# A change to a kernel

A Trainium2 kernel in Tile for eight cores. Each change is traced through the code before it is run; then its result is given, and at the end why.

## The inputs

From the reference program:

~~~python
kernel_name = 'mk_decoder_postln_d1_seqx_r8_0b9aef'
~~~

The reference program's inputs, by name, type and shape, before any split over the cores:

~~~text
x: bfloat16 [16, 256, 128]
ctx_1024: bfloat16 [16, 1601, 128]
L0_attn_Wr: bfloat16 [128, 128]
L0_attn_Wk: bfloat16 [128, 128]
L0_attn_Wv: bfloat16 [128, 128]
L0_attn_Wo: bfloat16 [128, 128]
L0_attn_decay: bfloat16 [128]
L0_attn_ln_w: bfloat16 [128]
L0_xattn_Wq: bfloat16 [128, 1024]
L0_xattn_bq: bfloat16 [1024]
L0_xattn_Wk: bfloat16 [128, 1024]
L0_xattn_bk: bfloat16 [1024]
L0_xattn_Wv: bfloat16 [128, 1024]
L0_xattn_bv: bfloat16 [1024]
L0_xattn_Wo: bfloat16 [1024, 128]
L0_xattn_bo: bfloat16 [128]
L0_ffn_Wr: bfloat16 [128, 8]
L0_ffn_W1: bfloat16 [8, 128, 512]
L0_ffn_W2: bfloat16 [8, 512, 128]
~~~

## The kernel

This version passes the check below.

~~~python
import ml_dtypes
import numpy as np
from concourse import mybir
import concourse.bass as bass
AF = mybir.ActivationFunctionType
OP = mybir.AluOpType
AX = mybir.AxisListType
BF = mybir.dt.bfloat16
F32 = mybir.dt.float32
U32 = mybir.dt.uint32
I32 = mybir.dt.int32
PSUM = bass.MemoryType.PSUM
P = 128
NU = 4
NCH = 13
H = 16
E = 8
LK = 1601
GROUPS = [list(range(8))]
DEN_MIN = 1e-25
DEN_MAX = 1e25
def input_shard_spec():
    return {}
def kernel(tc, ins, outs):
    nc = tc.nc
    out = outs[0]
    ident_np = np.eye(P, dtype=np.float32)
    bf_np = np.concatenate([ident_np, np.triu(np.ones((P, P), np.float32), 1)], axis=1).astype(ml_dtypes.bfloat16)
    consts_np = np.concatenate([ident_np, np.tile(np.arange(E, dtype=np.float32)[None], (P, 1))], axis=1)
    lower_np = np.repeat((np.arange(8)[None, :] < np.arange(8)[:, None]).astype(np.float32), E, axis=1)
    bf_d = nc.inline_tensor(bf_np, name="bf_tab")
    consts_d = nc.inline_tensor(consts_np, name="consts_tab")
    lower_d = nc.inline_tensor(lower_np, name="lower_tab")
    from contextlib import ExitStack
    with ExitStack() as es:
        sb = es.enter_context(tc.tile_pool(name="sb", bufs=1))
        wk = es.enter_context(tc.tile_pool(name="wk", bufs=2))
        ep = es.enter_context(tc.tile_pool(name="ep", bufs=19))
        hp = es.enter_context(tc.tile_pool(name="hp", bufs=4))
        psS = es.enter_context(tc.tile_pool(name="psS", bufs=2, space=PSUM))
        psO = es.enter_context(tc.tile_pool(name="psO", bufs=1, space=PSUM))
        psM = es.enter_context(tc.tile_pool(name="psM", bufs=3, space=PSUM))
        pid = nc.sync.partition_id()
        cvec = sb.tile([P, 2], BF, name="cvec")
        nc.sync.dma_start(out=cvec[:, 0:1], in_=ins["L0_attn_decay"][:].rearrange("(p o) -> p o", o=1))
        wa = sb.tile([P, 4, P], BF, name="wa")
        bfc = sb.tile([P, 2 * P], BF, name="bfc")
        nc.scalar.dma_start(out=wa[:, 0, :], in_=ins["L0_attn_Wk"][:, :])
        nc.scalar.dma_start(out=wa[:, 1, :], in_=ins["L0_attn_Wv"][:, :])
        nc.scalar.dma_start(out=wa[:, 2, :], in_=ins["L0_attn_Wr"][:, :])
        nc.scalar.dma_start(out=bfc[:], in_=bf_d[:, :])
        pid = nc.sync.partition_id()
        xs = sb.tile([P, NU, P], BF, name="xs")
        def load_x(b):
            nc.sync.dma_start(
                out=xs[:, 2 * b:2 * b + 2, :],
                in_=ins["x"][bass.ds(pid + 8 * b, 1), :, :].rearrange("o (u p) d -> p (o u) d", p=P),
            )
        cn = []
        for b in range(2):
            t = sb.tile([P, NCH, P], BF, name=f"cn{b}")
            nc.gpsimd.memset(t[64:128, 12, :], 0.0)
            cn.append(t)
        def load_ctx(b):
            nc.sync.dma_start(
                out=cn[b][:, 0:12, :],
                in_=ins["ctx_1024"][bass.ds(pid + 8 * b, 1), 0:1536, :].rearrange("o (p j) d -> p (o j) d", j=12),
            )
            nc.sync.dma_start(
                out=cn[b][0:65, 12, :],
                in_=ins["ctx_1024"][bass.ds(pid + 8 * b, 1), 1536:1601, :].rearrange("o p d -> p (o d)"),
            )
        wq = sb.tile([P, 1024], BF, name="wq")
        wkk = sb.tile([P, 1024], BF, name="wkk")
        wv = sb.tile([P, 1024], BF, name="wv")
        wo = sb.tile([P, 8, P], BF, name="wo")
        bqv = sb.tile([P, 16], BF, name="bqv")
        bo = sb.tile([1, P], BF, name="bo")
        wr = sb.tile([P, E], BF, name="wr")
        consts = sb.tile([P, P + E], F32, name="consts")
        lower = sb.tile([P, 64], F32, name="lower")
        w1 = sb.tile([P, E, 512], BF, name="w1")
        w2 = sb.tile([P, E, 4, P], BF, name="w2")
        load_x(0)
        nc.sync.dma_start(out=wa[:, 3, :], in_=ins["L0_attn_Wo"][:, :])
        nc.sync.dma_start(out=wq[:], in_=ins["L0_xattn_Wq"][:, :])
        nc.sync.dma_start(out=wkk[:], in_=ins["L0_xattn_Wk"][:, :])
        nc.sync.dma_start(out=cvec[:, 1:2], in_=ins["L0_attn_ln_w"][:].rearrange("(p o) -> p o", o=1))
        load_ctx(0)
        with nc.allow_non_contiguous_dma(reason="bias columns"):
            nc.sync.dma_start(out=bqv[:, 0:8], in_=ins["L0_xattn_bq"][:].rearrange("(c p) -> p c", p=P))
        nc.sync.dma_start(out=wv[:], in_=ins["L0_xattn_Wv"][:, :])
        load_x(1)
        load_ctx(1)
        nc.sync.dma_start(out=wo[:], in_=ins["L0_xattn_Wo"][:, :].rearrange("(c p) d -> p c d", p=P))
        with nc.allow_non_contiguous_dma(reason="bias columns"):
            nc.sync.dma_start(out=bqv[:, 8:16], in_=ins["L0_xattn_bv"][:].rearrange("(c p) -> p c", p=P))
        nc.sync.dma_start(out=bo[:], in_=ins["L0_xattn_bo"][:].rearrange("(o p) -> o p", o=1))
        nc.sync.dma_start(out=wr[:], in_=ins["L0_ffn_Wr"][:, :])
        nc.sync.dma_start(out=consts[:], in_=consts_d[:, :])
        nc.sync.dma_start(out=lower[:], in_=lower_d[bass.ds(pid, 1), :].to_broadcast([P, 64]))
        nc.sync.dma_start(out=w1[:], in_=ins["L0_ffn_W1"][:, :, :].rearrange("e d f -> d e f"))
        nc.sync.dma_start(out=w2[:], in_=ins["L0_ffn_W2"][:, :, :].rearrange("e (p c) d -> p e c d", c=4))
        identb = bfc[:, 0:P]
        ub = bfc[:, P:2 * P]
        identf = consts[:, 0:P]
        iota8 = consts[:, P:P + E]
        warm = sb.tile([P, 1], F32, name="warm")
        nc.vector.memset(warm[:], 0.0)
        nc.scalar.activation(warm[:], warm[:], AF.Tanh)
        onesb = sb.tile([P, P], BF, name="onesb")
        nc.vector.memset(onesb[:], 1.0)
        wkB = sb.tile([P, 8, 2, P], BF, name="wkB")
        nc.vector.memset(wkB[0:64, :, 1, :], 0.0)
        nc.vector.memset(wkB[64:128, :, 0, :], 0.0)
        onesf = sb.tile([P, P], F32, name="onesf")
        nc.gpsimd.memset(onesf[:], 1.0)
        meanb = sb.tile([P, 1], BF, name="meanb")
        nc.gpsimd.memset(meanb[:], 1.0 / 128)
        mhalf = sb.tile([P, 4], F32, name="mhalf")
        nc.gpsimd.memset(mhalf[:], -0.5)
        zf = sb.tile([P, 256], F32, name="zf")
        nc.gpsimd.memset(zf[:], 0.0)
        xT = sb.tile([P, NU * P], BF, name="xT")
        def x_turn(b):
            pt = psM.tile([P, 1024], BF, tag="m", name="pt")
            for k in range(2):
                nc.tensor.transpose(pt[:, k * P:(k + 1) * P], xs[:, 2 * b + k, :], identb)
            nc.vector.tensor_copy(xT[:, b * 256:b * 256 + 256], pt[:, 0:256])
        asum = sb.tile([P, 4], F32, name="asum")
        s4 = sb.tile([P, 4], F32, name="s4")
        hs = sb.tile([P, 8], F32, name="hs")
        wq3 = sb.tile([P, 4, P], BF, name="wq3")
        waT = sb.tile([P, 4, P], BF, name="waT")
        def tern_scale(i0, i1):
            nc.vector.tensor_reduce(out=asum[:, i0:i1], in_=wa[:, i0:i1, :], axis=AX.X, op=OP.add, apply_absolute_value=True)
            nc.vector.tensor_scalar(s4[:, i0:i1], asum[:, i0:i1], 1.0 / 128, 1e-5, OP.mult, OP.max)
            nc.vector.tensor_scalar(hs[:, i0:i1], s4[:, i0:i1], 0.5, None, OP.mult)
            nc.vector.tensor_scalar(hs[:, 4 + i0:4 + i1], s4[:, i0:i1], -0.5, None, OP.mult)
        def tern(i):
            neg = wk.tile([P, P], BF, tag="neg", name="neg")
            nc.vector.tensor_scalar(neg[:], wa[:, i, :], hs[:, 4 + i:5 + i], None, OP.is_lt)
            nc.vector.scalar_tensor_tensor(wq3[:, i, :], wa[:, i, :], hs[:, i:i + 1], neg[:], OP.is_gt, OP.subtract)
        def tern_turn(i0, i1):
            pt = psM.tile([P, 1024], BF, tag="m", name="pt")
            for i in range(i0, i1):
                nc.tensor.transpose(pt[:, i * P:(i + 1) * P], wq3[:, i, :], identb)
            return pt
        def tern_put(pt, i0, i1):
            nc.vector.tensor_copy(waT[:, i0:i1, :].rearrange("p a b -> p (a b)"), pt[:, i0 * P:i1 * P])
        dec = sb.tile([P, 1], F32, name="dec")
        decc = sb.tile([P, 1], F32, name="decc")
        dth = sb.tile([P, 1], F32, name="dth")
        gs = sb.tile([P, 256], F32, name="gs")
        nc.vector.memset(gs[:, 0:1], 1e10)
        skv = sb.tile([P, 1], F32, name="skv")
        lnwf = sb.tile([P, 1], F32, name="lnwf")
        sobc = sb.tile([P, P], F32, name="sobc")
        def decay0():
            nc.scalar.activation(dth[:], cvec[:, 0:1], AF.Tanh, scale=0.5)
            nc.vector.tensor_scalar(dec[:], dth[:], 0.5, 0.5, OP.mult, OP.add)
            nc.vector.tensor_scalar(decc[:], dec[:], 1e-7, None, OP.max)
            nc.vector.tensor_tensor_scan(gs[:, 1:P], decc[:].to_broadcast([P, P - 1]), zf[:, 1:P], 1e10, OP.mult, OP.add)
        def decay1():
            nc.vector.tensor_tensor_scan(gs[:, P:256], decc[:].to_broadcast([P, P]), zf[:, 0:P], gs[:, P - 1:P], OP.mult, OP.add)
        zhi = [sb.tile([P, P], BF, name=f"zhi{u}") for u in range(NU)]
        zsq = [sb.tile([P, P], BF, name=f"zsq{u}") for u in range(NU)]
        sts = {}
        def rwkv_mm(u):
            s = slice(u * P, (u + 1) * P)
            pkv = psM.tile([P, 512], F32, tag="m", name="pkv")
            for i in range(3):
                nc.tensor.matmul(pkv[:, i * P:(i + 1) * P], lhsT=waT[:, i, :], rhs=xT[:, s], start=(i == 0), stop=(i == 2))
            return pkv
        def rwkv_ew(u, pkv, mid=None):
            gsl = gs[:, (u % 2) * P:(u % 2 + 1) * P]
            kg = wk.tile([P, P], F32, tag="kg", name="kg")
            nc.vector.scalar_tensor_tensor(kg[:], gsl, 1.0, pkv[:, 0:P], OP.min, OP.mult)
            kv = wk.tile([P, P], F32, tag="kv", name="kv")
            nc.vector.scalar_tensor_tensor(kv[:], pkv[:, P:2 * P], skv[:], kg[:], OP.mult, OP.mult)
            rth = wk.tile([P, P], F32, tag="rth", name="rth")
            nc.scalar.activation(rth[:], pkv[:, 2 * P:3 * P], AF.Tanh, scale=hs[:, 2:3])
            rl = wk.tile([P, P], F32, tag="rl", name="rl")
            nc.scalar.activation(rl[:], rth[:], AF.Identity, scale=lnwf[:], bias=lnwf[:])
            if mid:
                mid()
            st = wk.tile([P, P], F32, tag="st", name="st")
            ini = 0.0 if u % 2 == 0 else sts[u - 1][:, P - 1:P]
            nc.vector.tensor_tensor_scan(st[:], decc[:].to_broadcast([P, P]), kv[:], ini, OP.mult, OP.add)
            sts[u] = st
            zz = wk.tile([P, P], BF, tag="zz", name="zz")
            nc.vector.scalar_tensor_tensor(zz[:], rth[:], 1.0, st[:], OP.add, OP.mult)
            nc.vector.tensor_tensor(zsq[u][:], zz[:], zz[:], OP.mult)
            nc.vector.tensor_tensor(zhi[u][:], rl[:], st[:], OP.mult)
        def rwkv(u):
            rwkv_ew(u, rwkv_mm(u))
        def layernorm(dst, src, tag, mid=None):
            st6 = wk.tile([P, 6], F32, tag="st6", name="st6")
            nc.vector.bn_stats(st6[:], src)
            mv = wk.tile([P, 2], F32, tag="mv", name="mv")
            nc.vector.bn_aggr(mv[:], st6[:])
            rstd = wk.tile([P, 1], F32, tag="rstd", name="rstd")
            ve = wk.tile([P, 1], F32, tag="ve", name="ve")
            nc.vector.tensor_scalar(ve[:], mv[:, 1:2], 1e-5, None, OP.add)
            nc.gpsimd.tensor_tensor(rstd[:], ve[:], mhalf[:, 0:1], OP.pow)
            if mid:
                mid()
            for d in dst:
                nc.vector.tensor_scalar(d, src, mv[:, 0:1], rstd[:], OP.subtract, OP.mult)
        x1 = [sb.tile([P, P], F32, name=f"x1_{u}") for u in range(NU)]
        x1y = [sb.tile([P, P], F32, name=f"x1y_{u}") for u in range(NU)]
        x1T = [sb.tile([P, P], BF, name=f"x1T_{u}") for u in range(NU)]
        x1bs = {}
        def attn_out(u, mid1=None, mid2=None):
            pa = psM.tile([P, 512], F32, tag="m", name="pa")
            nc.tensor.matmul(pa[:, P:P + 1], lhsT=zsq[u][:], rhs=meanb[:], start=True, stop=False)
            nc.tensor.matmul(pa[:, 0:P], lhsT=zhi[u][:], rhs=waT[:, 3, :], start=False, stop=True)
            ms = wk.tile([P, 1], F32, tag="ms", name="ms")
            nc.vector.tensor_scalar(ms[:], pa[:, P:P + 1], 1e-6, None, OP.add)
            rr = wk.tile([P, 1], F32, tag="rr", name="rr")
            nc.gpsimd.tensor_tensor(rr[:], ms[:], mhalf[:, 0:1], OP.pow)
            if mid1:
                mid1()
            t1 = wk.tile([P, P], F32, tag="t1", name="t1")
            nc.vector.scalar_tensor_tensor(t1[:], pa[:, 0:P], rr[:], sobc[:], OP.mult, OP.mult)
            t2 = wk.tile([P, P], F32, tag="t2", name="t2")
            nc.vector.tensor_tensor(t2[:], t1[:], xs[:, u, :], OP.add)
            x1b = wk.tile([P, P], BF, tag="x1b", name="x1b")
            layernorm([x1b[:], x1[u][:]], t2[:], "a", mid2)
            x1bs[u] = x1b
        def attn_turn(u):
            p2 = psM.tile([P, 1024], BF, tag="m", name="p2")
            nc.tensor.transpose(p2[:, 0:P], x1bs[u][:], identb)
            nc.vector.tensor_copy(x1T[u][:], p2[:, 0:P])
        wqT = sb.tile([P, 8, P], BF, name="wqT")
        def wq_turn():
            pt = psS.tile([P, 2048], BF, tag="sc", name="pt")
            for c in range(8):
                nc.tensor.transpose(pt[:, c * P:(c + 1) * P], wq[:, c * P:(c + 1) * P], identb)
            nc.scalar.copy(wqT[:].rearrange("p a b -> p (a b)"), pt[:, 0:1024])
        def wk_turn():
            pt = psS.tile([P, 2048], BF, tag="sc", name="pt")
            for c in range(8):
                nc.tensor.transpose(pt[:, c * P:(c + 1) * P], wkk[:, c * P:(c + 1) * P], identb)
            return pt
        def wk_put(pt, k):
            r = slice(64 * k, 64 * k + 64)
            nc.scalar.copy(wkB[r, :, k, :], pt[r, 0:1024].rearrange("p (a b) -> p a b", a=8))
        aw = sb.tile([P, H, P], BF, name="aw")
        def make_A(c):
            pa4 = psS.tile([P, 1024], F32, tag="sc", name="pa4")
            for k in range(4):
                nc.tensor.matmul(
                    pa4[:, k * 256:(k + 1) * 256], lhsT=wqT[:, c + k, :],
                    rhs=wkB[:, c + k, :, :].rearrange("p a b -> p (a b)"), start=(k % 2 == 0), stop=(k % 2 == 1),
                )
            nc.scalar.copy(aw[:, 2 * c:2 * c + 8, :].rearrange("p a b -> p (a b)"), pa4[:])
        qbias = sb.tile([P, H], F32, name="qbias")
        def make_qbias():
            pb = psM.tile([P, 512], F32, tag="m", name="pb")
            for h in range(H):
                nc.tensor.matmul(pb[:, h:h + 1], lhsT=wkB[:, h // 2, h % 2, :], rhs=bqv[:, h // 2:h // 2 + 1], start=(h == 0), stop=(h == H - 1))
            nc.vector.tensor_copy(qbias[:], pb[:, 0:H])
        cT = [sb.tile([P, NCH * P], BF, name=f"cT{b}") for b in range(2)]
        V = [[sb.tile([P, H, 65], BF, name=f"V{b}_{j}") for j in range(NCH)] for b in range(2)]
        for b in range(2):
            for j in range(NCH):
                if j < 12:
                    nc.gpsimd.memset(V[b][j][:, :, 64], 1.0)
                else:
                    nc.gpsimd.memset(V[b][j][:, :, 64], 0.0)
                    nc.gpsimd.memset(V[b][j][0:65, :, 64], 1.0)
        def ctx_T(b, part, eng):
            j0, j1 = ((0, 7), (7, 13))[part]
            p3 = psM.tile([P, 1024], BF, tag="m", name="p3")
            for j in range(j0, j1):
                nc.tensor.transpose(p3[:, (j - j0) * P:(j - j0 + 1) * P], cn[b][:, j, :], identb)
            if eng == "act":
                nc.scalar.copy(cT[b][:, j0 * P:j1 * P], p3[:, 0:(j1 - j0) * P])
            else:
                nc.vector.tensor_copy(cT[b][:, j0 * P:j1 * P], p3[:, 0:(j1 - j0) * P])
        def v_half(b, j, hh, eng, pool=None, tag="m"):
            pv2 = (pool or psM).tile([P, 512], F32, tag=tag, name="pv2")
            nc.tensor.matmul(pv2[:], lhsT=cT[b][:, j * P:(j + 1) * P], rhs=wv[:, hh * 512:(hh + 1) * 512], start=True, stop=True)
            src = pv2[:].rearrange("p (h d) -> p h d", d=64)
            dst = V[b][j][:, hh * 8:(hh + 1) * 8, 0:64]
            if eng == "act":
                nc.scalar.copy(dst, src)
            else:
                nc.vector.tensor_copy(dst, src)
        ybias = sb.tile([P, P], F32, name="ybias")
        yrow = sb.tile([1, P], F32, name="yrow")
        def make_yrow():
            pby = psM.tile([P, 512], F32, tag="m", name="pby")
            for c in range(8):
                nc.tensor.matmul(pby[0:1, 0:P], lhsT=bqv[:, 8 + c:9 + c], rhs=wo[:, c, :], start=(c == 0), stop=False)
            nc.tensor.matmul(pby[0:1, 0:P], lhsT=onesb[0:1, 0:1], rhs=bo[:], start=False, stop=True)
            nc.vector.tensor_copy(yrow[:], pby[0:1, 0:P])
        def make_ybias():
            pby = psM.tile([P, 512], F32, tag="m", name="pby")
            nc.tensor.matmul(pby[:, 0:P], lhsT=onesf[0:1, :], rhs=yrow[:], start=True, stop=True)
            nc.vector.tensor_copy(ybias[:], pby[:, 0:P])
        def x1_bias(u):
            nc.gpsimd.tensor_tensor(x1y[u][:], x1[u][:], ybias[:], OP.add)
        den = sb.tile([P, NU, H], F32, name="den")
        x2 = [sb.tile([P, P], F32, name=f"x2_{u}") for u in range(NU)]
        oh = [sb.tile([P, E], F32, name=f"oh_{u}") for u in range(NU)]
        ohb = [sb.tile([P, E], BF, name=f"ohb_{u}") for u in range(NU)]
        ptok = [sb.tile([P, 1], F32, name=f"ptok_{u}") for u in range(NU)]
        rnk = [sb.tile([P, E], F32, name=f"rnk_{u}") for u in range(NU)]
        acc = [sb.tile([P, P], F32, name=f"acc_{u}") for u in range(NU)]
        wrf = sb.tile([P, E], F32, name="wrf")
        obs = {}
        def finish_group(u, g, po):
            osb = wk.tile([P, 260], F32, tag="osb", name="osb")
            nc.vector.tensor_copy(osb[:], po[:, 0:260])
            o4 = osb[:].rearrange("p (h d) -> p h d", d=65)
            rd = wk.tile([P, 4], F32, tag="rd", name="rd")
            nc.vector.reciprocal(rd[:], o4[:, :, 64])
            ob = wk.tile([P, 4, 64], BF, tag="ob", name="ob")
            nc.vector.tensor_tensor(ob[:], o4[:, :, 0:64], rd[:].unsqueeze(2).to_broadcast([P, 4, 64]), OP.mult)
            nc.gpsimd.tensor_copy(den[:, u, 4 * g:4 * g + 4], o4[:, :, 64])
            obs[u, g] = ob
        def turn_group(u, g):
            ob = obs.pop((u, g))
            p4 = psM.tile([P, 1024], BF, tag="m", name="p4")
            for k in range(2):
                nc.tensor.transpose(p4[:, k * P:(k + 1) * P], ob[:, 2 * k:2 * k + 2, :].rearrange("p a b -> p (a b)"), identb)
            nc.vector.tensor_copy(OTs[u][:, 2 * g:2 * g + 2, :].rearrange("p a b -> p (a b)"), p4[:, 0:2 * P])
        qTs, OTs, xTbs = {}, {}, {}
        def qgroup(u, g):
            if g == 0:
                qTs[u] = wk.tile([P, H, P], BF, tag="qT", name="qT")
            pq = psM.tile([P, 512], F32, tag="m", name="pq")
            for k in range(4):
                nc.tensor.matmul(pq[:, k * P:(k + 1) * P], lhsT=aw[:, 4 * g + k, :], rhs=x1T[u][:], start=(k == 0), stop=(k == 3))
            nc.vector.tensor_tensor(
                qTs[u][:, 4 * g:4 * g + 4, :], pq[:].rearrange("p (a b) -> p a b", a=4),
                qbias[:, 4 * g:4 * g + 4].unsqueeze(2).to_broadcast([P, 4, P]), OP.add,
            )
        pos = {}
        def scores(u, i, between):
            b = u // 2
            S = psS.tile([P, 1024], F32, tag="sc", name="S")
            bus = (2 * i, 2 * i + 1)
            for k, bu in enumerate(bus):
                g, j = divmod(bu, NCH)
                nc.tensor.matmul(
                    S[:, k * 512:(k + 1) * 512], lhsT=cT[b][:, j * P:(j + 1) * P],
                    rhs=qTs[u][:, 4 * g:4 * g + 4, :].rearrange("p a b -> p (a b)"), start=True, stop=True,
                )
                if k == 0:
                    between()
            Et = ep.tile([P, 1024], BF, tag="E", name="Et")
            nc.scalar.activation(Et[:], S[:], AF.Exp, scale=0.125)
            return [(u, Et, k, bu) for k, bu in enumerate(bus)]
        def av(item):
            u, Et, k, bu = item
            b = u // 2
            g, j = divmod(bu, NCH)
            if j == 0:
                pos[g] = psO.tile([P, 512], F32, tag="o", name="po")
                if g == 0:
                    OTs[u] = wk.tile([P, 8, P], BF, tag="OT", name="OT")
            po = pos[g]
            for h in range(4):
                nc.tensor.matmul(
                    po[:, h * 65:(h + 1) * 65], lhsT=Et[:, k * 512 + h * P:k * 512 + (h + 1) * P],
                    rhs=V[b][j][:, 4 * g + h, :], start=(j == 0 and h == 0), stop=(j == NCH - 1 and h == 3),
                )
            if j == NCH - 1:
                finish_group(u, g, po)
        def post(u):
            py = psM.tile([P, 512], F32, tag="m", name="py")
            for c in range(8):
                nc.tensor.matmul(py[:, 0:P], lhsT=OTs[u][:, c, :], rhs=wo[:, c, :], start=(c == 0), stop=(c == 7))
            t2 = wk.tile([P, P], F32, tag="t2", name="t2")
            nc.vector.tensor_tensor(t2[:], py[:, 0:P], x1y[u][:], OP.add)
            layernorm([x2[u][:]], t2[:], "x")
        xTfs = {}
        def x2_turn(u):
            p5 = psM.tile([P, 512], F32, tag="m", name="p5")
            nc.tensor.transpose(p5[:, 0:P], x2[u][:], identf)
            xTf = wk.tile([P, P], F32, tag="xTf", name="xTf")
            nc.vector.tensor_copy(xTf[:], p5[:, 0:P])
            xTb = wk.tile([P, P], BF, tag="xTb", name="xTb")
            nc.vector.tensor_copy(xTb[:], xTf[:])
            xTbs[u], xTfs[u] = xTb, xTf
        def route(u):
            xTf = xTfs[u]
            p6 = psM.tile([P, 512], F32, tag="m", name="p6")
            nc.tensor.matmul(p6[:, 0:E], lhsT=xTf[:], rhs=wrf[:], start=True, stop=True)
            lg = wk.tile([P, E], F32, tag="lg", name="lg")
            nc.vector.tensor_copy(lg[:], p6[:, 0:E])
            m8 = wk.tile([P, E], F32, tag="m8", name="m8")
            nc.vector.max(m8[:], lg[:])
            i8 = wk.tile([P, E], U32, tag="i8", name="i8")
            nc.vector.max_index(i8[:], m8[:], lg[:])
            fi = wk.tile([P, 1], F32, tag="fi", name="fi")
            nc.vector.tensor_copy(fi[:], i8[:, 0:1])
            nc.vector.tensor_scalar(oh[u][:], iota8, fi[:], None, OP.is_equal)
            nc.vector.tensor_copy(ohb[u][:], oh[u][:])
            nm = wk.tile([P, 1], F32, tag="nm", name="nm")
            nc.vector.tensor_scalar(nm[:], m8[:, 0:1], -1.0, None, OP.mult)
            ex = wk.tile([P, E], F32, tag="ex", name="ex")
            se = wk.tile([P, 1], F32, tag="se", name="se")
            nc.scalar.activation(ex[:], lg[:], AF.Exp, bias=nm[:], accum_out=se[:])
            nc.vector.reciprocal(ptok[u][:], se[:])
        def rank(u):
            p7 = psM.tile([P, 512], F32, tag="m", name="p7")
            first = u % 2 == 0
            nc.tensor.matmul(p7[:, 0:E], lhsT=ub, rhs=ohb[u][:], start=True, stop=first)
            if not first:
                nc.tensor.matmul(p7[:, 0:E], lhsT=onesb[:], rhs=ohb[u - 1][:], start=False, stop=True)
            nc.vector.tensor_copy(rnk[u][:], p7[:, 0:E])
        def ffn_mm2(u, e, hb, pool, tag):
            pz = pool.tile([P, 512], F32, tag=tag, name="pz")
            for c in range(4):
                nc.tensor.matmul(pz[:, 0:P], lhsT=hb[:, c * P:(c + 1) * P], rhs=w2[:, e, c, :], start=(c == 0), stop=(c == 3))
            if e == 0:
                nc.vector.tensor_scalar(acc[u][:], pz[:, 0:P], oh[u][:, 0:1], None, OP.mult)
            else:
                nc.vector.scalar_tensor_tensor(acc[u][:], pz[:, 0:P], oh[u][:, e:e + 1], acc[u][:], OP.mult, OP.add)
        def ffn_mm1(u, e, dst):
            w1e = w1[:, e, :].rearrange("p (f c) -> p c f", c=4)
            for c in range(4):
                nc.tensor.matmul(dst[:, c * P:(c + 1) * P], lhsT=w1e[:, c, :], rhs=xTbs[u][:], start=(c == 0), stop=(c == 3))
        hbs_ = {}
        def ffn1(u, e, eng="dve"):
            ph = psM.tile([P, 512], F32, tag="m", name="ph")
            ffn_mm1(u, e, ph[:])
            hb = wk.tile([P, 512], BF, tag="hb", name="hb")
            if eng == "act":
                nc.scalar.activation(hb[:], ph[:], AF.Relu)
            else:
                nc.vector.tensor_scalar(hb[:], ph[:], 0.0, None, OP.max)
            hbs_[u, e] = hb
        def ffn2(u, e):
            ffn_mm2(u, e, hbs_.pop((u, e)), psM, "m")
        def ffn_tail(u):
            hbs = []
            for e2 in range(4):
                ph = psS.tile([P, 1024], F32, tag="sc", name="ph")
                for k in range(2):
                    ffn_mm1(u, 2 * e2 + k, ph[:, k * 512:(k + 1) * 512])
                for k in range(2):
                    hb = hp.tile([P, 512], BF, tag="hbt", name="hbt")
                    if k == 0:
                        nc.scalar.activation(hb[:], ph[:, 0:512], AF.Relu)
                    else:
                        nc.vector.tensor_scalar(hb[:], ph[:, 512:1024], 0.0, None, OP.max)
                    hbs.append(hb)
                if e2 > 0:
                    for k in range(2):
                        e = 2 * e2 - 2 + k
                        ffn_mm2(u, e, hbs[e], psM, "m")
            for e in (6, 7):
                ffn_mm2(u, e, hbs[e], psM, "m")
        low3 = lower[:].rearrange("p (r e) -> p r e", e=E)
        allc = [sb.tile([P, 8, E + 1], F32, name=f"allc{b}") for b in range(2)]
        tot0 = sb.tile([P, E], F32, name="tot0")
        def counts(b):
            cnt = wk.tile([P, E + 1], F32, tag="cnt", name="cnt")
            p8 = psM.tile([P, 512], F32, tag="m", name="p8")
            nc.tensor.matmul(p8[:, E:E + 1], lhsT=onesb[:], rhs=bads[b][:], start=True, stop=False)
            for k in range(2):
                nc.tensor.matmul(p8[:, 0:E], lhsT=onesb[:], rhs=ohb[2 * b + k][:], start=False, stop=(k == 1))
            nc.vector.tensor_copy(cnt[:], p8[:, 0:E + 1])
            return cnt
        bads = [sb.tile([P, 1], BF, name=f"bads{b}") for b in range(2)]
        def check_range(b):
            d2 = den[:, 2 * b:2 * b + 2, :].rearrange("p a b -> p (a b)")
            okh = wk.tile([P, 2 * H], F32, tag="okh", name="okh")
            nc.vector.tensor_scalar(okh[:], d2, DEN_MAX, None, OP.is_le)
            okb = wk.tile([P, 2 * H], F32, tag="okb", name="okb")
            oks = wk.tile([P, 1], F32, tag="oks", name="oks")
            nc.vector.scalar_tensor_tensor(okb[:], d2, DEN_MIN, okh[:], OP.is_ge, OP.mult, accum_out=oks[:])
            nc.vector.tensor_scalar(bads[b][:], oks[:], -1.0, 2.0 * H, OP.mult, OP.add)
        def send_counts(b, cnt):
            with tc.collective(replica_groups=GROUPS, shared_outs=[allc[b][:]], sems=1) as cc:
                (rs,) = cc.sems
                cc.remote_dma_broadcast_einops(allc[b][:], cnt[:], remote_sem=rs, repeat="R p f -> S p R f")
                cc.wait_inc(rs, 16, acquire=[allc[b][:]])
        mine = [sb.tile([P, 2, P], BF, name=f"mine{b}") for b in range(2)]
        every = [sb.tile([P, 8, 256], BF, name=f"every{b}") for b in range(2)]
        pre = [sb.tile([P, E], F32, name=f"pre{b}") for b in range(2)]
        def prefix(b):
            ml = wk.tile([P, 8, E], F32, tag="ml", name="ml")
            nc.vector.tensor_tensor(ml[:], allc[b][:, :, 0:E], low3, OP.mult)
            nc.vector.tensor_reduce(out=pre[b][:], in_=ml[:].rearrange("p r e -> p e r"), axis=AX.X, op=OP.add)
            if b == 0:
                nc.vector.tensor_reduce(out=tot0[:], in_=allc[0][:, :, 0:E].rearrange("p r e -> p e r"), axis=AX.X, op=OP.add)
            else:
                nc.vector.tensor_tensor(pre[1][:], pre[1][:], tot0[:], OP.add)
        kps = {}
        def keep(u):
            rk = wk.tile([P, E], F32, tag="rk", name="rk")
            nc.vector.tensor_tensor(rk[:], rnk[u][:], pre[u // 2][:], OP.add)
            rt = wk.tile([P, 1], F32, tag="rt", name="rt")
            rj = wk.tile([P, E], F32, tag="rj", name="rj")
            nc.vector.scalar_tensor_tensor(rj[:], rk[:], 1.0, oh[u][:], OP.mult, OP.mult, accum_out=rt[:])
            kps[u] = wk.tile([P, 1], F32, tag=f"kp{u}", name=f"kp{u}")
            nc.vector.tensor_scalar(kps[u][:], rt[:], 512.0, ptok[u][:], OP.is_lt, OP.mult)
        def final(u):
            b, k = divmod(u, 2)
            t2 = wk.tile([P, P], F32, tag="t2", name="t2")
            nc.vector.scalar_tensor_tensor(t2[:], acc[u][:], kps[u][:], x2[u][:], OP.mult, OP.add)
            layernorm([mine[b][:, k, :]], t2[:], "f")
        def gather(b):
            with tc.collective(replica_groups=GROUPS, shared_outs=[every[b][:]], sems=1) as cc:
                (rs2,) = cc.sems
                cc.remote_dma_broadcast_einops(every[b][:], mine[b][:].rearrange("p u d -> p (u d)"), remote_sem=rs2, repeat="R p f -> S p R f")
                cc.wait_inc(rs2, 16, acquire=[every[b][:]])
            for r4 in range(2):
                nc.sync.dma_start(
                    out=out[8 * b + 4 * r4:8 * b + 4 * r4 + 4, :, :].rearrange("r (t p) d -> p (r t) d", p=P),
                    in_=every[b][:, 4 * r4:4 * r4 + 4, :].rearrange("p r (t d) -> p (r t) d", t=2),
                )
        ENG = mybir.EngineType
        def spin(n, w=512):
            pw = psO.tile([P, 512], F32, tag="o", name="pw")
            for _ in range(n):
                nc.tensor.matmul(pw[:, 0:w], lhsT=wkB[:, 0, 0, :], rhs=wkB[:, 0:4, :, :].rearrange("p a b c -> p (a b c)")[:, 0:w], start=True, stop=True)
        with tc.manual_schedule(engines={ENG.PE, ENG.Activation, ENG.DVE}):
            tern_scale(0, 3)
            x_turn(0)
            for i in range(3):
                tern(i)
            wq_turn()
            pt = tern_turn(0, 3)
            nc.vector.scalar_tensor_tensor(skv[:], s4[:, 0:1], 0.5, s4[:, 1:2], OP.mult, OP.mult)
            tern_scale(3, 4)
            tern_put(pt, 0, 3)
            ptk = wk_turn()
            decay0()
            nc.vector.tensor_copy(lnwf[:], cvec[:, 1:2])
            pkv = rwkv_mm(0)
            dg = sb.tile([P, P], F32, name="dg")
            nc.gpsimd.tensor_scalar(dg[:], identb, s4[:, 3:4], None, OP.mult)
            rwkv_ew(0, pkv, lambda: tern(3))
            pt = tern_turn(3, 4)
            wk_put(ptk, 0)
            wk_put(ptk, 1)
            pso = psM.tile([P, 512], F32, tag="m", name="pso")
            nc.tensor.matmul(pso[:, 0:P], lhsT=onesf[:], rhs=dg[:], start=True, stop=True)
            tern_put(pt, 3, 4)
            nc.vector.tensor_copy(sobc[:], pso[:, 0:P])
            attn_out(0, lambda: ctx_T(0, 0, "dve"), lambda: ctx_T(0, 1, "dve"))
            make_A(0)
            attn_turn(0)
            make_qbias()
            qgroup(0, 0)
            make_A(4)
        fills = {}
        def at(step, fn):
            fills.setdefault(step, []).append(fn)
        V0_END = 16
        for k in range(2 * NCH):
            at(k * V0_END // (2 * NCH), lambda k=k: v_half(0, k // 2, k % 2, "act" if k % 3 == 0 else "dve", *((psO, "o") if k % 4 == 3 else (psM, "m"))))
        for g in range(1, 4):
            at(5 * g - 2, lambda g=g: qgroup(0, g))
        at(4, lambda: decay1())
        at(4, lambda: rwkv(1))
        at(9, lambda: attn_out(1))
        at(14, lambda: attn_turn(1))
        for g in range(4):
            at((20, 23, 29, 36)[g], lambda g=g: qgroup(1, g))
        at(22, lambda: ctx_T(1, 0, "dve"))
        at(24, lambda: ctx_T(1, 1, "dve"))
        for k in range(2 * NCH):
            at(30 + k * 24 // (2 * NCH), lambda k=k: v_half(1, k // 2, k % 2, "dve" if k % 3 == 0 else "act"))
        at(19, lambda: nc.vector.tensor_copy(wrf[:], wr[:]))
        at(25, make_yrow)
        at(27, make_ybias)
        for u in range(2):
            at(28, lambda u=u: x1_bias(u))
        at(24, lambda: x_turn(1))
        at(27, lambda: rwkv(2))
        at(30, lambda: rwkv(3))
        at(33, lambda: attn_out(2))
        at(38, lambda: attn_turn(2))
        at(36, lambda: attn_out(3))
        at(41, lambda: attn_turn(3))
        for u in range(2, 4):
            at(44, lambda u=u: x1_bias(u))
        for u in (2, 3):
            for g in range(4):
                at(26 * u - 8 + 6 * g, lambda u=u, g=g: qgroup(u, g))
        def after_unit(u, t):
            at(t + 5, lambda: post(u))
            at(t + 9, lambda: x2_turn(u))
            at(t + 11, lambda: route(u))
            at(t + 14, lambda: rank(u))
            every_ = 2 if u < 2 else 1
            for e in range(E):
                at(t + 12 + every_ * e, lambda e=e: ffn1(u, e, "act" if u == 0 or e % 4 == 3 else "dve"))
                at(t + 13 + every_ * e, lambda e=e: ffn2(u, e))
            if u == 1:
                at(t + 16, lambda: check_range(0))
                at(t + 17, lambda: cn0.update(c=counts(0)))
                at(t + 17, lambda: send_counts(0, cn0["c"]))
                at(t + 30, lambda: (prefix(0), keep(0), keep(1)))
                at(t + 32, lambda: (final(0), final(1)))
                at(t + 35, lambda: gather(0))
        cn0 = {}
        pend = []
        todo = []
        def fill_one():
            if todo:
                todo.pop(0)()
        def av_one(step):
            u, Et, k, bu = pend[0]
            av(pend.pop(0))
            g, j = divmod(bu, NCH)
            if j == NCH - 1:
                at(step + 2, lambda: turn_group(u, g))
                if g == 3 and u < 3:
                    after_unit(u, step)
        with tc.manual_schedule(engines={ENG.PE, ENG.Activation}):
            for step in range(26 * NU):
                todo += fills.pop(step, [])
                pend += scores(step // 26, step % 26, fill_one)
                if step < V0_END:
                    n = 0
                else:
                    n = min(4, max(0, len(pend) - 4))
                if n == 0:
                    fill_one()
                for _ in range(n):
                    av_one(step)
                    fill_one()
                while len(todo) > 1:
                    fill_one()
            step = 26 * NU
            while pend:
                av_one(step)
                todo += fills.pop(step, [])
                fill_one()
                step += 1
            while fills or todo:
                todo += fills.pop(step, [])
                while todo:
                    fill_one()
                step += 1
        post(3)
        x2_turn(3)
        route(3)
        rank(3)
        check_range(1)
        send_counts(1, counts(1))
        ffn_tail(3)
        prefix(1)
        keep(2)
        keep(3)
        final(2)
        final(3)
        gather(1)
        flg = sb.tile([P, 2], F32, name="flg")
        for b in range(2):
            nc.vector.tensor_reduce(out=flg[:, b:b + 1], in_=allc[b][:, :, E], axis=AX.X, op=OP.add)
        flgi = sb.tile([P, 1], I32, name="flgi")
        nc.vector.tensor_tensor(flgi[:], flg[:, 0:1], flg[:, 1:2], OP.add)
        def attention_max(u):
            b = u // 2
            for g in range(4):
                qgroup(u, g)
            Ob = sb.tile([P, H, 64], BF, tag="Obm", name="Ob")
            with tc.For_i(0, H, 1) as h:
                qh = wk.tile([P, P], BF, tag="qh", name="qh")
                nc.vector.tensor_copy(qh[:], qTs[u][:, bass.ds(h, 1), :].rearrange("p a b -> p (a b)"))
                m2 = wk.tile([P, 2], F32, tag="m2m", name="m2")
                Ss = []
                for k in range(2):
                    S = psS.tile([P, 1024], F32, tag="sc", name="S")
                    w = 1024 if k == 0 else LK - 1024
                    for c in range(0, w, 512):
                        n = min(512, w - c)
                        nc.tensor.matmul(S[:, c:c + n], lhsT=qh[:], rhs=cT[b][:, k * 1024 + c:k * 1024 + c + n], start=True, stop=True)
                    nc.vector.tensor_reduce(out=m2[:, k:k + 1], in_=S[:, 0:w], axis=AX.X, op=OP.max)
                    Ss.append((S, w))
                nm = wk.tile([P, 1], F32, tag="nmm", name="nm")
                nc.vector.tensor_tensor(nm[:], m2[:, 0:1], m2[:, 1:2], OP.max)
                nc.vector.tensor_scalar(nm[:], nm[:], -0.125, None, OP.mult)
                Em = cn[0][:].rearrange("p a b -> p (a b)")
                nc.vector.memset(Em[:, LK:NCH * P], 0.0)
                for k, (S, w) in enumerate(Ss):
                    nc.scalar.activation(Em[:, k * 1024:k * 1024 + w], S[:, 0:w], AF.Exp, bias=nm[:], scale=0.125)
                ET = cn[1][:].rearrange("p a b -> p (a b)")
                for j0, j1 in ((0, 7), (7, 13)):
                    p3 = psM.tile([P, 1024], BF, tag="m", name="p3")
                    for j in range(j0, j1):
                        nc.tensor.transpose(p3[:, (j - j0) * P:(j - j0 + 1) * P], Em[:, j * P:(j + 1) * P], identb)
                    nc.vector.tensor_copy(ET[:, j0 * P:j1 * P], p3[:, 0:(j1 - j0) * P])
                po = psO.tile([P, 512], F32, tag="o", name="po")
                for j in range(NCH):
                    vh = wk.tile([P, 65], BF, tag="vhm", name="vh")
                    nc.vector.tensor_copy(vh[:], V[b][j][:, bass.ds(h, 1), :].rearrange("p a b -> p (a b)"))
                    nc.tensor.matmul(po[:, 0:65], lhsT=ET[:, j * P:(j + 1) * P], rhs=vh[:], start=(j == 0), stop=(j == NCH - 1))
                rd = wk.tile([P, 1], F32, tag="rdm", name="rd")
                nc.vector.reciprocal(rd[:], po[:, 64:65])
                nc.vector.tensor_scalar(Ob[:, bass.ds(h, 1), :].rearrange("p a b -> p (a b)"), po[:, 0:64], rd[:], None, OP.mult)
            OTs[u] = wk.tile([P, 8, P], BF, tag="OT", name="OT")
            p4 = psM.tile([P, 1024], BF, tag="m", name="p4")
            for k in range(8):
                nc.tensor.transpose(p4[:, k * P:(k + 1) * P], Ob[:, 2 * k:2 * k + 2, :].rearrange("p a b -> p (a b)"), identb)
            nc.vector.tensor_copy(OTs[u][:].rearrange("p a b -> p (a b)"), p4[:])
        outside = nc.values_load(flgi[0:1, 0:1], min_val=0, max_val=1 << 20)
        with tc.If(outside > 0):
            for u in range(NU):
                attention_max(u)
                post(u)
                x2_turn(u)
                route(u)
                rank(u)
                ffn_tail(u)
            for b in range(2):
                send_counts(b, counts(b))
                prefix(b)
                for k in range(2):
                    keep(2 * b + k)
                    final(2 * b + k)
                gather(b)
~~~

## The check

Each version is built for the chip and then run in the instruction-level simulator with its race detector on. The run must end, and the outputs must be finite and agree with the reference within bounds. A version can fail by a data race, a semaphore race, a deadlock, NaN or inf, wrong values, a read of memory that it has not written, or a refusal by the build. The simulator fills memory that was never written with NaN and refuses most reads of bytes that still belong to an earlier tile. Tile gives a tile its slot at its first write; tiles of one tag take their slots in the order in which the code first writes them, while other ready work may be reordered; a deadlock over slots is found when the kernel is built.

## Change 1, to the kernel above

~~~diff
--- before.py
+++ after.py
@@ -35,7 +35,7 @@
     with ExitStack() as es:
         sb = es.enter_context(tc.tile_pool(name="sb", bufs=1))
         wk = es.enter_context(tc.tile_pool(name="wk", bufs=2))
-        ep = es.enter_context(tc.tile_pool(name="ep", bufs=19))
+        ep = es.enter_context(tc.tile_pool(name="ep", bufs=8))
         hp = es.enter_context(tc.tile_pool(name="hp", bufs=4))
         psS = es.enter_context(tc.tile_pool(name="psS", bufs=2, space=PSUM))
         psO = es.enter_context(tc.tile_pool(name="psO", bufs=1, space=PSUM))
@@ -156,8 +156,9 @@
         skv = sb.tile([P, 1], F32, name="skv")
         lnwf = sb.tile([P, 1], F32, name="lnwf")
         sobc = sb.tile([P, P], F32, name="sobc")
+        def decay_th():
+            nc.scalar.activation(dth[:], cvec[:, 0:1], AF.Tanh, scale=0.5)
         def decay0():
-            nc.scalar.activation(dth[:], cvec[:, 0:1], AF.Tanh, scale=0.5)
             nc.vector.tensor_scalar(dec[:], dth[:], 0.5, 0.5, OP.mult, OP.add)
             nc.vector.tensor_scalar(decc[:], dec[:], 1e-7, None, OP.max)
             nc.vector.tensor_tensor_scan(gs[:, 1:P], decc[:].to_broadcast([P, P - 1]), zf[:, 1:P], 1e10, OP.mult, OP.add)
@@ -255,6 +256,14 @@
                     rhs=wkB[:, c + k, :, :].rearrange("p a b -> p (a b)"), start=(k % 2 == 0), stop=(k % 2 == 1),
                 )
             nc.scalar.copy(aw[:, 2 * c:2 * c + 8, :].rearrange("p a b -> p (a b)"), pa4[:])
+        def make_A_half(c):
+            pa2 = psM.tile([P, 512], F32, tag="m", name="pa2")
+            for k in range(2):
+                nc.tensor.matmul(
+                    pa2[:, k * 256:(k + 1) * 256], lhsT=wqT[:, c + k, :],
+                    rhs=wkB[:, c + k, :, :].rearrange("p a b -> p (a b)"), start=(k == 0), stop=(k == 1),
+                )
+            nc.scalar.copy(aw[:, 2 * c:2 * c + 4, :].rearrange("p a b -> p (a b)"), pa2[:])
         qbias = sb.tile([P, H], F32, name="qbias")
         def make_qbias():
             pb = psM.tile([P, 512], F32, tag="m", name="pb")
@@ -437,9 +446,9 @@
             hbs_[u, e] = hb
         def ffn2(u, e):
             ffn_mm2(u, e, hbs_.pop((u, e)), psM, "m")
-        def ffn_tail(u):
-            hbs = []
-            for e2 in range(4):
+        def ffn_tail(u, first=0):
+            hbs = [None] * (2 * first)
+            for e2 in range(first, 4):
                 ph = psS.tile([P, 1024], F32, tag="sc", name="ph")
                 for k in range(2):
                     ffn_mm1(u, 2 * e2 + k, ph[:, k * 512:(k + 1) * 512])
@@ -450,7 +459,7 @@
                     else:
                         nc.vector.tensor_scalar(hb[:], ph[:, 512:1024], 0.0, None, OP.max)
                     hbs.append(hb)
-                if e2 > 0:
+                if e2 > first:
                     for k in range(2):
                         e = 2 * e2 - 2 + k
                         ffn_mm2(u, e, hbs[e], psM, "m")
@@ -521,42 +530,53 @@
             pw = psO.tile([P, 512], F32, tag="o", name="pw")
             for _ in range(n):
                 nc.tensor.matmul(pw[:, 0:w], lhsT=wkB[:, 0, 0, :], rhs=wkB[:, 0:4, :, :].rearrange("p a b c -> p (a b c)")[:, 0:w], start=True, stop=True)
+        V_PRE = 8
         with tc.manual_schedule(engines={ENG.PE, ENG.Activation, ENG.DVE}):
+            spin(8)
+            decay_th()
             tern_scale(0, 3)
             x_turn(0)
             for i in range(3):
                 tern(i)
+            spin(2)
             wq_turn()
             pt = tern_turn(0, 3)
             nc.vector.scalar_tensor_tensor(skv[:], s4[:, 0:1], 0.5, s4[:, 1:2], OP.mult, OP.mult)
-            tern_scale(3, 4)
+            decay0()
             tern_put(pt, 0, 3)
             ptk = wk_turn()
-            decay0()
             nc.vector.tensor_copy(lnwf[:], cvec[:, 1:2])
+            tern_scale(3, 4)
             pkv = rwkv_mm(0)
             dg = sb.tile([P, P], F32, name="dg")
             nc.gpsimd.tensor_scalar(dg[:], identb, s4[:, 3:4], None, OP.mult)
+            wk_put(ptk, 0)
             rwkv_ew(0, pkv, lambda: tern(3))
+            wk_put(ptk, 1)
+            ctx_T(0, 0, "act")
             pt = tern_turn(3, 4)
-            wk_put(ptk, 0)
-            wk_put(ptk, 1)
+            ctx_T(0, 1, "act")
             pso = psM.tile([P, 512], F32, tag="m", name="pso")
             nc.tensor.matmul(pso[:, 0:P], lhsT=onesf[:], rhs=dg[:], start=True, stop=True)
             tern_put(pt, 3, 4)
             nc.vector.tensor_copy(sobc[:], pso[:, 0:P])
-            attn_out(0, lambda: ctx_T(0, 0, "dve"), lambda: ctx_T(0, 1, "dve"))
+            attn_out(0)
             make_A(0)
+            for k in range(4):
+                v_half(0, k, 0, "act")
             attn_turn(0)
             make_qbias()
             qgroup(0, 0)
-            make_A(4)
+            for k in range(4, V_PRE):
+                v_half(0, k, 0, "act")
         fills = {}
         def at(step, fn):
             fills.setdefault(step, []).append(fn)
-        V0_END = 16
-        for k in range(2 * NCH):
-            at(k * V0_END // (2 * NCH), lambda k=k: v_half(0, k // 2, k % 2, "act" if k % 3 == 0 else "dve", *((psO, "o") if k % 4 == 3 else (psM, "m"))))
+        halves = [(j, hh) for hh in range(2) for j in range(NCH)]
+        for i, (j, hh) in enumerate(halves[V_PRE:]):
+            at(i, lambda j=j, hh=hh: v_half(0, j, hh, "dve"))
+        at(3, lambda: make_A_half(4))
+        at(6, lambda: make_A_half(6))
         for g in range(1, 4):
             at(5 * g - 2, lambda g=g: qgroup(0, g))
         at(4, lambda: decay1())
@@ -567,8 +587,8 @@
             at((20, 23, 29, 36)[g], lambda g=g: qgroup(1, g))
         at(22, lambda: ctx_T(1, 0, "dve"))
         at(24, lambda: ctx_T(1, 1, "dve"))
-        for k in range(2 * NCH):
-            at(30 + k * 24 // (2 * NCH), lambda k=k: v_half(1, k // 2, k % 2, "dve" if k % 3 == 0 else "act"))
+        for i, (j, hh) in enumerate(halves):
+            at(26 + i * 34 // (2 * NCH), lambda i=i, j=j, hh=hh: v_half(1, j, hh, "act" if i % 3 == 0 else "dve"))
         at(19, lambda: nc.vector.tensor_copy(wrf[:], wr[:]))
         at(25, make_yrow)
         at(27, make_ybias)
@@ -591,10 +611,9 @@
             at(t + 9, lambda: x2_turn(u))
             at(t + 11, lambda: route(u))
             at(t + 14, lambda: rank(u))
-            every_ = 2 if u < 2 else 1
-            for e in range(E):
-                at(t + 12 + every_ * e, lambda e=e: ffn1(u, e, "act" if u == 0 or e % 4 == 3 else "dve"))
-                at(t + 13 + every_ * e, lambda e=e: ffn2(u, e))
+            for e in range(E if u < 2 else 4):
+                at(t + 12 + 2 * e, lambda e=e: ffn1(u, e, "act" if e % 4 == 3 else "dve"))
+                at(t + 14 + 2 * e, lambda e=e: ffn2(u, e))
             if u == 1:
                 at(t + 16, lambda: check_range(0))
                 at(t + 17, lambda: cn0.update(c=counts(0)))
@@ -620,10 +639,7 @@
             for step in range(26 * NU):
                 todo += fills.pop(step, [])
                 pend += scores(step // 26, step % 26, fill_one)
-                if step < V0_END:
-                    n = 0
-                else:
-                    n = min(4, max(0, len(pend) - 4))
+                n = max(0, len(pend) - 4)
                 if n == 0:
                     fill_one()
                 for _ in range(n):
@@ -643,6 +659,7 @@
                     fill_one()
                 step += 1
         post(3)
+        ffn_tail(2, 2)
         x2_turn(3)
         route(3)
         rank(3)
~~~

### Trace

1. The diff in order.
 - `ep` goes from 19 to 8 buffers (tag `E`, [P,1024] BF).
 - `decay_th` takes the Tanh that writes `dth` out of `decay0`.
 - `make_A_half(c)` is new: two matmuls into a [P,512] F32 tile of `psM` tag `m`, copied to `aw[:, 2c:2c+4]`.
 - `ffn_tail` gains `first`.
 - The prologue gains `spin(8)` and `spin(2)` (`psO` tag `o`, reading `wkB`), reorders `tern_scale(3, 4)`, `decay0` and `wk_put`, moves `ctx_T(0, *)` to ACT, and issues eight `v_half`s; `make_A(4)` leaves.
 - The V fills for both batches are reordered and retimed.
 - FFN fills use a step of 2, with only four experts for u=2.
 - The AV drain becomes `n = max(0, len(pend) - 4)`.
 - `ffn_tail(2, 2)` follows `post(3)`.

2. Do eight `E` slots suffice? Step 0 leaves pend at 2, step 1 at 4. Step 2 brings it to 6 and pops 2, and every later step repeats 6 to 4. Two items share one `Et`, so at most three tiles hold pending items, plus those whose matmuls are in flight. The pops in trace order release a slot without depending on a later `Et`. Eight slots cannot cycle.

3. Is V written before AV reads it? Pre-issued: j=0..7 with hh=0. `halves[V_PRE:]` gives j=8..12 hh=0 at steps 0..4, then hh=1 j=0..12 at steps 5..17. AV pops bu 2(s-2) and the next one at step s. First trip: step 2 reads j=0,1 of group 0, which the prologue wrote. j=8 is read at step 6 and written at step 0. Group 2 (heads 8..11, so hh=1) starts with bu 26 at step 15; its j=0 half came at step 5, and j=12 (bu 38, step 21) came at step 17. `while len(todo) > 1` carries at most one fill over. For batch 1, fills run from step 26 to 26+25*34//26 = 58; u=2 begins scoring at 52 and reads hh=1 from step 67, while hh=0 ends at 41. `ctx_T(1, *)` at 22 and 24 precede step 26. The order holds.

4. Is `aw` complete for each `qgroup`? `make_A(0)` writes heads 0..7. `make_A_half(4)` writes 8..11 at step 3, before `qgroup(0, 2)` at step 8. `make_A_half(6)` writes 12..15 at step 6, before `qgroup(0, 3)` at 13. Each half output is 2 x 256 fp32 = 2 KiB, one bank; `start=(k == 0)` clears the bank once and the second matmul overwrites its own columns with clear bits, as the Trainium skill's PSUM page describes. This closes on the `start` flag.

5. Do the three `m` slots cycle in the prologue? The order of first writes is x_turn `pt`, tern `pt`, `pkv`, `p3` (part 0), tern(3) `pt`, `p3` (part 1), `pso`, `pa`, four `v_half`s, `p2`, `pb`, `pq`, then the other four `v_half`s. The fourth needs x_turn's DVE copy, early. The fifth needs `tern_put(pt, 0, 3)`, before `rwkv_ew` on DVE. The sixth needs `pkv` read by DVE and by ACT's `rth`; those wait on `wk_put(ptk, 0)`, whose producer `wk_turn` is already issued on PE. `pso` needs ACT's copy of part 0, behind `rl` and `wk_put(ptk, 1)`, or `tern_put(pt, 3, 4)` on DVE, whichever frees its slot first; `rl` needs `lnwf`, issued on DVE earlier. `pa` needs `tern_put(pt, 3, 4)`, which waits on none of these later matmuls. `v_half` tiles then need part 1's copy and `sobc`'s copy; `dg` needs `s4[:, 3:4]`, issued on DVE before `rwkv_ew`. No cycle appears. The two `pw` tiles share the one `o` slot in PE order, and the first `po` follows them.

6. Moved reads: `decay_th()` precedes `decay0()`, and `dth` reads `cvec[:, 0:1]`, loaded first. `s4[:, 0:2]` for `skv` comes from `tern_scale(0, 3)`. `rwkv_ew` uses `hs[:, 2:3]`; `tern(3)` uses `hs` columns 3 and 7, after the moved `tern_scale(3, 4)`. All are written first.

7. `spin(8)` is now the first call in the block; the earlier code defined `spin` but never called it. It reads `lhsT=wkB[:, 0, 0, :]` and, with w=512, `rhs=wkB[:, 0:4, :, :]` flattened, columns 0..511: chunks c=0,1 with both k, all 128 partitions. Who writes those bytes? Before the block: `nc.vector.memset(wkB[0:64, :, 1, :], 0.0)` and `nc.vector.memset(wkB[64:128, :, 0, :], 0.0)`. The remaining quarters, `wkB[0:64, :, 0, :]` and `wkB[64:128, :, 1, :]`, are written only in `wk_put`: `nc.scalar.copy(wkB[r, :, k, :], ...)` with r = 64k..64k+63.

8. Where does `wk_put` sit? `wk_put(ptk, 0)` comes after `rwkv_mm(0)`, and `wk_put(ptk, 1)` after `rwkv_ew`. Both follow `spin(8)` and `spin(2)` in trace order, and PE and ACT are under manual schedule. `wk_put` writes after the spin reads in the trace, so dependency tracking also makes it wait for them. On every schedule, partitions 0..63 of the stationary operand (c=0, k=0) are unwritten, and so are two 128-column pieces of the moving operand in partitions 64..127.

9. Could it be harmless because `pw` is never read? The results reach no output: the next `po` starts with `start=True`. But the matmul itself reads never-written SBUF, filled with NaN, in all ten matmuls, and the check names such a read as a failure. A zero on one side does not rescue it: the read itself is the failure.

10. Remaining places. `ffn_tail(2, 2)`: hbs starts as four Nones, e2=2 appends 4 and 5, e2=3 appends 6 and 7 and consumes 4 and 5, then 6 and 7 follow. `acc[2]` was begun by e=0..3 in the fills, and `xTbs[2]` is still held because `x2_turn(3)` comes after. At step t+14 `ffn2(0)` is appended before `ffn1(1)`, so two `hb` slots suffice.

11. Weighing: slots, V order and the FFN split hold. The certain fault is the first PE work, `spin(8)`, reading halves of `wkB` that only the later `wk_put` fills. It is met at the very start of the run, before any output. It may be reported as NaN along the way, but its nature is a read of never-written memory; that is the forecast.

Verdict before the run: it reads memory that it has not written, or goes out of bounds (chance of passing: 8 in 100).

### Result

The version read memory that it had not written, or went out of bounds.

~~~text
concourse.bass_interp.WorkerFailure: Worker process crashed during simulation: 1 (exit code 1), 2 (exit code 1), 3 (exit code 1), 4 (exit code 1), 5 (exit code 1), 6 (exit code 1), 7 (exit code 1), 8 (exit code 1)
Worker 1 raised RuntimeError: Attempt to read data for sbuf tensor wkB_168 (id: 25) accessed memory that's partially uninitialized
(The other workers' errors are in this exception's `raised`, and on stderr.)
~~~

## Trying a fix

Steps 7 and 8 found this: the message's "sbuf tensor wkB_168" is `wkB`, partially uninitialized when `spin(8)` reads it, identically on workers 1 to 8. One memset of all of `wkB` before the block supplies the missing quarters for both spins, and `wk_put` still overwrites them later.

~~~diff
--- before.py
+++ after.py
@@ -112,6 +112,5 @@
         nc.vector.memset(onesb[:], 1.0)
         wkB = sb.tile([P, 8, 2, P], BF, name="wkB")
-        nc.vector.memset(wkB[0:64, :, 1, :], 0.0)
-        nc.vector.memset(wkB[64:128, :, 0, :], 0.0)
+        nc.vector.memset(wkB[:], 0.0)
         onesf = sb.tile([P, P], F32, name="onesf")
         nc.gpsimd.memset(onesf[:], 1.0)
~~~

The memset covers all 128 partitions and both k halves, so both spins read zeros and the off-diagonal quarters stay zero. `wk_put` now also overwrites memset bytes, a dependency that Tile tracks. PE, ACT and DVE follow trace order in the prologue, and by step 5 no slot cycle appears; 8 `E` slots and the V order hold. The remaining risk is a second fault hidden behind this early stop. Chance of passing: 88 in 100.

The patched version passed the check.

The run confirms that filling all of `wkB` before `spin(8)` removes the failure; the patched version was not run on a chip. This cures the fault and gives up no part of the change; the quarters that `wk_put` fills are now written twice. One reading goes too far: "identically on workers 1 to 8". The message gives exit code 1 for all eight, but the text about `wkB` only for Worker 1.

## Why change 1 failed

The rule is the check's own: a version can fail by a read of memory that it has not written, even if the result is not used. Before the change `spin` was defined but never called, and the calls that read `wkB`, in `make_A` and `make_qbias`, came after both calls of `wk_put`.

On a chip the outputs would likely be unharmed (not run): nothing reads `pw`, and by the Trainium skill's PSUM page the first `av` matmul with `start` clears the bank's bits, so the first matmul on each head's columns overwrites what `pw` left.

The trace in hindsight. The forecast of the trace was right. Steps 7 and 8 decided it and hold: they matched the bytes that `spin` reads against the two memsets and found the rest written only by the later `wk_put`. One clause of step 5 is too wide: ACT's `rth` queues behind `wk_put(ptk, 0)`, but the DVE reads of `pkv` do not wait on it. Step 8 lists two unwritten pieces of the moving operand in partitions 64..127; two more lie in partitions 0..63. Step 10 gives a wrong reason for `xTbs[2]`: tag `xTb` has two slots and `x2_turn(3)` takes the one of u=1, so `xTbs[2]` would be held in either order. The result settles step 9's doubt: an unread `pw` does not excuse the read. The failing run reached the simulator, so its build found no deadlock over slots; it says nothing of V order or the FFN split; the patched version keeps all three and passed.

To carry over. When warm-up matmuls are added ahead of the code that fills their operand, list which partitions and columns of that operand are written by then; memsets of only half a tile do not cover a read of all of it, even if the result is discarded.
